# A change to a kernel

A Trainium2 kernel in raw Bass for eight cores. Each change is traced through the code before it is run; then its result is given, and at the end why.

## The inputs

From the reference program:

~~~python
kernel_name = 'mk_seq_preln_d1_jaxref_r2_bf8abe'
_drawn_inputs = setup_inputs
def setup_inputs(seed: int=0):
    np.random.seed(seed)
    _w = jnp.asarray
    def _L0_attn_setup():
        import jax, jax.numpy as jnp
        import numpy as np
        import math
        B, T, E, H = (4, 1024, 512, 16)
        D = E // H
        rng = jax.random.key(seed)
        k1, k2, k3, k4, k5 = jax.random.split(rng, 5)
        scale_w = 1.0 / math.sqrt(E)
        return {'query': jax.random.normal(k1, (B, T, E), jnp.float32), 'key': jax.random.normal(k2, (B, T, E), jnp.float32), 'value': jax.random.normal(k3, (B, T, E), jnp.float32), 'in_proj_weight': jax.random.normal(k4, (3 * E, E), jnp.float32) * scale_w, 'out_proj_weight': jax.random.normal(k5, (E, E), jnp.float32) * scale_w}
    _L0_attn_in = _L0_attn_setup()
    def _L0_ffn_setup():
        import jax, jax.numpy as jnp
        import numpy as np
        from jax import lax
        T, B, I, M, O = (128, 64, 512, 512, 512)
        def _xavier(key, shape):
            fan_out, fan_in = shape
            limit = float(np.sqrt(6.0 / (fan_in + fan_out)))
            return jax.random.uniform(key, shape, jnp.float32, -limit, limit)
        key = jax.random.key(seed)
        ks = jax.random.split(key, 9)
        x = jax.random.normal(ks[0], (T, B, I), jnp.float32)
        return {'x': x, 'wf': _xavier(ks[1], (M, I)), 'uf': _xavier(ks[2], (M, M)), 'bf': jnp.zeros((M,), jnp.float32), 'wi': _xavier(ks[3], (M, I)), 'ui': _xavier(ks[4], (M, M)), 'bi': jnp.zeros((M,), jnp.float32), 'wc': _xavier(ks[5], (M, I)), 'uc': _xavier(ks[6], (M, M)), 'bc': jnp.zeros((M,), jnp.float32), 'wo': _xavier(ks[7], (O, I)), 'uo': _xavier(ks[8], (O, M)), 'bo': jnp.zeros((O,), jnp.float32), 'in_c': jnp.zeros((M,), jnp.float32)}
    _L0_ffn_in = _L0_ffn_setup()
    _d = {'L0_attn_query': _L0_attn_in['query'], 'L0_attn_key': _L0_attn_in['key'], 'L0_attn_value': _L0_attn_in['value'], 'L0_attn_in_proj_weight': _L0_attn_in['in_proj_weight'], 'L0_attn_out_proj_weight': _L0_attn_in['out_proj_weight'], 'L0_ffn_wf': _L0_ffn_in['wf'], 'L0_ffn_uf': _L0_ffn_in['uf'], 'L0_ffn_bf': _L0_ffn_in['bf'], 'L0_ffn_wi': _L0_ffn_in['wi'], 'L0_ffn_ui': _L0_ffn_in['ui'], 'L0_ffn_bi': _L0_ffn_in['bi'], 'L0_ffn_wc': _L0_ffn_in['wc'], 'L0_ffn_uc': _L0_ffn_in['uc'], 'L0_ffn_bc': _L0_ffn_in['bc'], 'L0_ffn_wo': _L0_ffn_in['wo'], 'L0_ffn_uo': _L0_ffn_in['uo'], 'L0_ffn_bo': _L0_ffn_in['bo'], 'L0_ffn_in_c': _L0_ffn_in['in_c']}
    _x0 = _d['L0_attn_query']
    _d['L0_attn_query'] = jax.random.normal(jax.random.fold_in(jax.random.key(seed), 1), (8, 1024, 512), dtype=_x0.dtype)
    del _x0
    return _d
def setup_inputs(seed=0):
    import zlib
    import numpy as np
    out = dict(_drawn_inputs(seed))
    spreads = {'L0_ffn_bf': (0.0, 0.795),
     'L0_ffn_bi': (0.0, 0.713),
     'L0_ffn_bc': (0.0, 0.1),
     'L0_ffn_bo': (0.0, 0.1),
     'L0_ffn_in_c': (0.0, 0.8)}
    factors = {}
    for name, (base, spread) in spreads.items():
        noise = np.random.default_rng([zlib.crc32(name.encode()), seed]).standard_normal(out[name].shape)
        drawn = base * np.exp(spread * noise) if base else spread * noise
        out[name] = jnp.asarray(drawn.astype(out[name].dtype))
    for name, factor in factors.items():
        out[name] = (out[name] * factor).astype(out[name].dtype)
    return out
~~~

## The kernel

This version passes the check below. Parts that the changes do not touch are left out, as marked.

~~~python
from contextlib import ExitStack
import numpy as np
import concourse.bass as bass
from concourse import mybir
ALU = mybir.AluOpType
ACT = mybir.ActivationFunctionType
AX_X = mybir.AxisListType.X
F32 = mybir.dt.float32
F16 = mybir.dt.float16
BF16 = mybir.dt.bfloat16
U32 = mybir.dt.uint32
CORES = 8
P = 128
B, T, E = 8, 1024, 512
H, D = 16, 32
NQ = T // CORES
TT = T // P
# ... lines 18 to 24 left out
HL = 2
# ... lines 26 to 69 left out
          (1, 1): (("output_x", 5), ("output_x_copy", 5)), (1, 2): (("output_x", 6), ("output_x_copy", 6)), (1, 3): (("state_start",),), (1, 4): (("gate_x", 0, 0),),
          (1, 5): (("gate_x", 0, 1),)}
def unit_index(n, u):
    return n * UNITS + u
def normalisation():
    at = {}
    def put(unit, *step):
        at.setdefault(unit, []).append(step)
    for b in range(2, B):
        start = (b - 2) * NG * UNITS
        later = start + (THIRD_LATER if b == 2 else 0)
        chunks = THIRD_CHUNKS_AT if b == 2 else CHUNKS_AT
        for pair, unit in enumerate(THIRD_STATS_AT if b == 2 else STATS_AT):
            put(start + unit, "token_stats", b, pair)
        put(later + MOMENTS_OUT_AT, "token_moments", b)
        put(later + MOMENTS_IN_AT, "moments_in", b)
        for e, first in enumerate(chunks):
            put(start + (LOAD_FIRST_AT[e] if e < 2 else chunks[e - 2] + LOAD_AFTER), "load_chunk", b, e)
            for after, stage in CHUNK_STAGES:
                put(start + first + after, stage, b, e)
    return at
def timeline():
    steps = []
    def add(*step):
        steps.append(step)
    def keys(n, half):
        for part in range(2):
            add("keys", n, half, part)
    def second_batch(at):
        for stage, e in SECOND_AT.get(at, ()):
            add(stage, *(1, e)[:1 if e is None else 2])
    def weights(r):
        add("weight_tops", r)
        add("weight_split", r)
    add("first_loads")
    add("constants")
    def first_tiles(half, *stages):
# ... lines 107 to 169 stand in the diff
    for n in range(GROUPS):
        b, g = divmod(n, NG)
        for u in range(UNITS):
            if u or n + 2 >= GROUPS:
                add("scores", n, u)
            else:
                add("keys", n + 2, *KEYS_AT[0][0])
                add("scores", n, u)
            if u == 6 and n + 1 < GROUPS:
                add("max_parts", n + 1)
            if n == 0:
                second_batch(u)
            for step in later.get(unit_index(n, u), ()):
                add(*step)
            maxima = [("max_chunk", n + 1, k) for k in MAX_AT.get(u, ())] if n + 1 < GROUPS else []
            if (n, u) == (GROUPS - 3, 3):
                add("keys_low", GROUPS - 1, 1)
            for step in maxima[:1]:
                add(*step)
            if n + 2 < GROUPS:
                for half, part in KEYS_AT.get(u, ())[0 if u else 1:]:
                    add("keys", n + 2, half, part)
            if b + 1 < B:
                for k, part in VALUES_AT.get(u, ()):
                    add("values_in", b + 1, 2 * g + k, part)
                if (g, u) == (0, 7):
                    add("queries", b + 1)
            for step in maxima[1:]:
                add(*step)
            if u in (1, 3) and n + 2 < GROUPS and (n, u) != (GROUPS - 3, 3):
                add("keys_low", n + 2, u // 2)
            if u in (5, 7) and b + 1 < B:
                add("values_low", b + 1, 2 * g + u // 6)
            if (g, u) == (1, 0) and b + 1 < B:
                add("queries_low", b + 1)
            for stage, at in TAIL.items():
                if b and (g, u) == at:
# ... lines 207 to 266 left out
def work_uses():
    uses = {}
    for stage, *at in TIMELINE:
        if stage in ("first_turn", "queries", "max_rows", "heads_turn", "project_out", "ln2_turn", "output_x", "output_c",
                     "piece_reduce", "piece_scale") or \
                stage in ("keys", "values_in") and at[-1] == 1:
            key = (stage, *(at[:-1] if stage in ("keys", "values_in") else at))
# ... lines 274 to 277 left out
def build(nc, a):
    with ExitStack() as ctx:
# ... lines 280 to 325 left out
        token_moments = sb("token_moments", [P, 2, TT], F32)
# ... lines 327 to 358 left out
        xs_first = pt[:, :].bitcast(F32).rearrange("p (k e) -> p k e", k=TT)
        first_parts = v[:, 0:TT * HL * E].rearrange("p (t l e) -> p t l e", t=TT, l=HL)
# ... lines 361 to 368 left out
        zx_slots = [ks[:, slot * HG * T:slot * HG * T + B * E].bitcast(F32).rearrange("p (b e) -> p b e", b=B // 2)
                    for slot in ((GROUPS - 3) % K_SLOTS, (GROUPS - 2) % K_SLOTS)]
# ... lines 371 to 381 left out
        own = sem("own")
        xs_first_loaded, xt_first_loaded = slots("xs_first_loaded", TT // 2), slots("xt_first_loaded", EC)
        first_normed, first_high, first_low, first_turned = sem("first_normed"), sem("first_high"), slots("first_low"), slots("first_turned")
        xs_loaded, stats_done, var_done, eps_added = slots("xs_loaded"), sem("stats_done"), sem("var_done"), sem("eps_added")
        moments_done, moments_stored, moments_loaded = sem("moments_done"), sem("moments_stored"), sem("moments_loaded")
        xt_loaded, centered, scaled = slots("xt_loaded"), sem("centered"), sem("scaled")
        xn_high, xn_done = sem("xn_high"), sem("xn_done")
        w_loaded, w_top, w_all, w_scaled = slots("w_loaded", 4), sem("w_top"), sem("w_all"), sem("w_scaled")
        w_turned, w_row = sem("w_turned"), sem("w_row")
        w_in_place, w_high, w_done = sem("w_in_place"), sem("w_high"), sem("w_done")
        work_ready = sem("work_ready")
        k_high, k_done, k_stacked = sem("k_high"), sem("k_done"), sem("k_stacked")
        q_high, q_done, q_stacked = sem("q_high"), sem("q_done"), sem("q_stacked")
        v_high, v_done = sem("v_high"), sem("v_done")
        max_ready, max_read, max_split, max_in = sem("max_ready"), sem("max_read"), sem("max_split"), sem("max_in")
        scores_ready, exp_done, p_done, values_done = sem("scores_ready"), sem("exp_done"), sem("p_done"), sem("values_done")
        heads_copied, heads_normed = sem("heads_copied"), sem("heads_normed")
        parts_high, parts_done, turned_done = sem("parts_high"), sem("parts_done"), sem("turned_done")
        own_loaded, x1_done, x1_stored = sem("own_loaded"), sem("x1_done"), sem("x1_stored")
        var2_done, eps2_added, rstd2_done, x2_normed, x2_stored = sem("var2_done"), sem("eps2_added"), sem("rstd2_done"), sem("x2_normed"), sem("x2_stored")
        piece_loaded, piece_topped = slots("piece_loaded"), sem("piece_topped")
        ff_topped, ff_rowed, ff_scaled = sem("ff_topped"), sem("ff_rowed"), sem("ff_scaled")
        piece_high, piece_done, piece_stored = sem("piece_high"), sem("piece_done"), slots("piece_stored")
        w_gates_loaded, u_gates_loaded = slots("w_gates_loaded", GATES), slots("u_gates_loaded", GATES)
        w_out_loaded, u_out_loaded = sem("w_out_loaded"), sem("u_out_loaded")
        x2_loaded, x1_loaded = slots("x2_loaded", B), sem("x1_loaded")
        bo_loaded = sem("bo_loaded")
        z_ready, gates_done, c_done, zx_done = sem("z_ready"), sem("gates_done"), sem("c_done"), sem("zx_done")
        state_done, pre_done, h_done = sem("state_done"), sem("pre_done"), sem("h_done")
        out_done, out_stored = slots("out_done"), sem("out_stored")
        def bank_of(use):
            return WORK + use % WORK_BANKS
        def work(use):
            return ps[:, bank_of(use), :]
        def tokens_at(b, pair):
            return xs_first[:, 2 * pair:2 * pair + 2] if b < 2 else xs_v[:, pair % 2]
# ... lines 418 to 424 stand in the diff
            return (b - 1) * EC + e
        def turned_tile(t):
            return work(USE["first_turn", t]).bitcast(F16).rearrange("p (l e t) -> p l e t", l=HL, e=EC)
        def run(stages):
            for stage, *at in TIMELINE:
                if stage in stages:
                    stages[stage](*at)
        def values_until(n):
            return n * UNITS
        block = ctx.enter_context(nc.Block())
        @block.sync
        def _(sp):
            def load_tokens(b, pair):
                if b == 1:
                    for s in range(2):
                        sp.wait_ge(first_low[s], pair + 1)
                elif b and (b, pair) >= (2, 2):
                    sp.wait_ge(stats_done, b * TT + 2 * (pair - 1))
                tokens = a["x_nat"][b]
                if b == 0:
                    tokens = tokens.rearrange("p t e -> (p t) e").rearrange("(t p) e -> p t e", p=P)
                sp.dma_start(tokens_at(b, pair), tokens[:, 2 * pair:2 * pair + 2, :]
                             ).then_inc(xs_first_loaded[pair] if b < 2 else xs_loaded[pair % 2], 16)
            def load_chunk(b, e):
                if b > 1:
                    sp.wait_ge(xn_done, chunk_index(b, e) - 1)
                sp.dma_start(chunk_at(b, e), a["x_t"][b, e]
                             ).then_inc(xt_first_loaded[e] if b < 2 else xt_loaded[e % 2], 16)
            def load_piece(k):
                i = k % PIECES
                if k >= 2:
                    sp.wait_ge(piece_topped, min(k - 1, PIECES))
                if k - 2 >= PIECES:
# ... lines 458 to 466 stand in the diff
                sp.dma_start(c_start[:, :], a["c_start"]).then_inc(misc_loaded, 16)
                load_chunk(1, 0)
                load_chunk(1, 1)
                sp.dma_start(p32[:, 1, :, 0:OWN], a["mask_t"]).then_inc(mask_loaded, 16)
                sp.dma_start(piece[:, :], a["mask_q"]).then_inc(mask_loaded, 16)
            def first_low_(t):
                if t % 2:
                    load_tokens(1, t // 2)
            def weight_low(i):
                if i == 0:
                    sp.wait_ge(w_done, 1)
                    sp.dma_start(w_raw[3], a["w_att"][3]).then_inc(w_loaded[3], 16)
            def second_loads():
                sp.wait_ge(w_done, 2)
                load_chunk(1, 2)
                load_chunk(1, 3)
                load_tokens(2, 0)
                load_tokens(2, 1)
            def token_stats(b, pair):
                k = b * TT // 2 + pair + 2
                if b >= 2 and k < B * TT // 2:
                    load_tokens(*divmod(k, TT // 2))
            def moments_out(b):
                sp.wait_ge(moments_done, b + 2)
                sp.dma_start(moments_dram[b].rearrange("r (p t) -> p r t", t=TT), token_moments[:, :, :]
                             ).then_inc(moments_stored, 16)
            def moments_in(b):
                sp.wait_ge(moments_stored, 16 * b)
                if b > 1:
                    sp.wait_ge(scaled, chunk_index(b, 0))
                sp.dma_start(moments_v[:, :, :].rearrange("p r t -> p (r t)"),
                             moments_dram[b].rearrange("r t -> (r t)").partition_broadcast(P)).then_inc(moments_loaded, 16)
            def keys_low(n, half):
                if half == 0:
                    return
                sp.wait_ge(k_done, 2 * n + 2)
                if n >= K_SLOTS:
                    sp.wait_ge(scores_ready, unit_index(n - K_SLOTS + 1, 0))
                elif n == K_SLOTS - 1:
                    sp.wait_ge(w_done, 3)
# ... lines 507 to 539 left out
            def load_ff(part):
# ... lines 541 to 545 left out
                if part == 0:
                    sp.wait_ge(scaled, chunk_index(B, 0))
                    load("wo", w_out2, w_out_loaded)
                    sp.wait_ge(work_ready, USE["keys", (B - 1) * NG - 1, 1] + 1)
# ... lines 550 to 557 left out
                if part == 2:
                    sp.wait_ge(work_ready, USE["keys", GROUPS - 1, 1] + 1)
# ... lines 560 to 575 left out
            run({"first_loads": first_loads, "first_low": first_low_, "weight_low": weight_low,
                 "second_loads": second_loads, "token_stats": token_stats, "token_moments": moments_out,
                 "moments_in": moments_in, "load_chunk": load_chunk, "keys_low": keys_low,
# ... lines 579 to 583 left out
        def _(pe):
            def take(use):
# ... lines 586 to 588 left out
                if stage == "first_turn":
                    pe.wait_ge(first_turned[at[0] % 2], at[0] // 2 + 1)
                if stage == "keys":
# ... lines 592 to 610 left out
            def weight_tops(r):
# ... lines 612 to 652 left out
            def first_turn(t):
                use = USE["first_turn", t]
                take(use)
                pe.wait_ge(made, MADE_FIRST)
                pe.wait_ge(first_low[t % 2], t // 2 + 1)
                turn_parts(use, lambda l, e: first_parts[:, t, l, e * P:(e + 1) * P])
            def queries(b):
                use = USE["queries", b]
                take(use)
                pe.wait_ge(w_done, 2)
# ... lines 663 to 669 left out
            def keys(n, half, part):
                b, m = divmod(n, NG)
                use = USE["keys", n, half]
                if part == 0:
                    take(use)
                    pe.wait_ge(w_done, 1)
                xn_until(b, 2 * part + 1, (half + 1) * TT // 2)
                last = three_pass(work(use), lambda l, e: w_in_v[:, l, e, E + m * P:E + (m + 1) * P],
                                  lambda l, e: xn_v[:, b % 2, l, e, half * HALF:(half + 1) * HALF],
                                  part == 0, part == 1, range(2 * part, 2 * part + 2))
                if part == 1:
                    last.then_inc(work_ready, 1)
            def values_in(b, t, part):
                use = USE["values_in", b, t]
                if part == 0:
                    take(use)
                    pe.wait_ge(w_done, 3)
# ... lines 687 to 761 left out
            def project_out(b):
# ... lines 763 to 765 left out
                pe.wait_ge(w_done, 4)
# ... lines 767 to 785 left out
                               lambda l, e: x2[:, t, l, e, :], g == 0, False)
            def gate_c(t, m):
                pe.wait_ge(c_done, EC * (t + 1))
                for g in range(GATES):
                    if t == 0 and m == 0:
                        pe.wait_ge(u_gates_loaded[g], 16)
                    last = three_pass(gate_bank(m)[:, g * NQ:(g + 1) * NQ],
                                      lambda l, e: u_gates[g][:, l, e, m * P:(m + 1) * P],
                                      lambda l, e: c_parts[:, t % 2, l, e, :], False, g == GATES - 1)
                last.then_inc(z_ready, 1)
            def output_x(b):
                use = USE["output_x", b]
                take(use)
                pe.wait_ge(w_out_loaded, 16)
                pe.wait_ge(x2_loaded[b], 16)
                three_pass(work(use), lambda l, e: x2[:, b, l, e, :], lambda l, e: w_out2[:, l, e, :],
                           True, True).then_inc(work_ready, 1)
            def output_c():
                use = USE["output_c",]
                take(use)
                pe.wait_ge(u_out_loaded, 16)
                for e in range(EC):
                    pe.wait_ge(c_done, EC * B + e + 1)
                    last = three_pass(work(use), lambda l, e: c_parts[:, B % 2, l, e, :], lambda l, e: u_out2[:, l, e, :],
                                      True, True, (e,))
                last.then_inc(work_ready, 1)
            run({"first_turn": first_turn, "queries": queries, "keys": keys, "values_in": values_in, "max_chunk": max_chunk,
                 "max_rows": max_rows, "scores": scores, "values": values, "heads_turn": heads_turn,
                 "ln2_turn": ln2_turn, "project_out": project_out, "gate_x": gate_x, "gate_c": gate_c,
                 "output_x": output_x, "output_c": output_c, "weight_tops": weight_tops, "piece_reduce": piece_reduce,
                 "piece_scale": piece_scale})
        @block.scalar
        def _(act):
            def filled(use):
                act.wait_ge(work_ready, use + 1)
            def weight_split(r):
                act.wait_ge(w_scaled, r + 1)
# ... lines 823 to 829 stand in the diff
                                             ).then_inc(w_high, 1)
            def masks():
                act.wait_ge(misc_loaded, 32)
                for g in range(GATES):
                    nc.scalar.activation(gate_bias[:, g], bias[:, g], ACT.Copy, scale=SIGMOID_HALF[g])
                act.wait_ge(mask_loaded, 32)
                nc.scalar.activation(mask_t[:, :, :], p32[:, 1, :, 0:OWN], ACT.Copy).then_inc(masks_made, 1)
                nc.scalar.activation(mask_q[:, :], piece[:, :], ACT.Copy).then_inc(masks_made, 1)
            def first_high_(t):
                act.wait_ge(first_normed, t + 1)
                nc.scalar.activation(first_parts[:, t, 0], xs_first[:, t], ACT.Copy).then_inc(first_high, 1)
            def first_copy(t):
                if t % 2:
                    return
                filled(USE["first_turn", t])
                nc.scalar.activation(xn_v[:, 0, :, :, t * P:(t + 1) * P], turned_tile(t), ACT.Copy).then_inc(first_turned[0], 1)
            def chunk_high(b, e):
                k = chunk_index(b, e)
                act.wait_ge(scaled, k + 1)
                if b >= 2 and e == 0:
                    act.wait_ge(work_ready, USE["keys", (b - 1) * NG - 1, 1] + 1)
                nc.scalar.activation(xn_v[:, b % 2, 0, e], chunk_at(b, e), ACT.Copy).then_inc(xn_high, 1)
            def queries(b):
                filled(USE["queries", b])
                if b:
                    act.wait_ge(q_stacked, 16 * STACK_DMAS * b)
                nc.scalar.activation(qstage[:, 0], work(USE["queries", b]).rearrange("p (m q) -> p m q", m=NG),
                                     ACT.Copy).then_inc(q_high, 1)
            def keys(n, half, part):
                if part == 0:
                    return
                use = USE["keys", n, half]
                filled(use)
                if n and half == 0:
                    act.wait_ge(k_stacked, 16 * STACK_DMAS * n)
                nc.scalar.activation(kstage_v[:, 0, half * HALF:(half + 1) * HALF], work(use), ACT.Copy
                                     ).then_inc(k_high, 1)
            def values_in(b, t, part):
# ... lines 868 to 873 left out
                if b == 1 and t == 0:
                    act.wait_ge(w_done, 4)
# ... lines 876 to 938 left out
                act.wait_ge(z_ready, count + 1)
                if count >= 2:
                    act.wait_ge(c_done, EC + count - 1)
                for g in range(GATES):
                    last = nc.scalar.activation(gates[:, count % 2, g], ps[:, MAXB + m, g * NQ:(g + 1) * NQ], ACT.Tanh,
                                                bias=gate_bias[:, g, m:m + 1], scale=gate_scale[:, g:g + 1])
                last.then_inc(gates_done, 1)
            def output_x_copy(b):
                use = USE["output_x", b]
                filled(use)
                if b % (B // 2) == 0:
                    act.wait_ge(scores_ready, unit_index(GROUPS - 2 + b // (B // 2), 0))
                nc.scalar.activation(zx[b], work(use), ACT.Copy).then_inc(zx_done, 1)
            def output(b):
                act.wait_ge(pre_done, b + 1)
                if b >= 2:
                    act.wait_ge(out_done[b % 2], b // 2)
                nc.scalar.activation(h_out[:, b % 2], pre[:, b % 2], ACT.Tanh).then_inc(h_done, 1)
            run({"masks": masks, "first_high": first_high_, "first_copy": first_copy,
                 "weight_split": weight_split, "chunk_high": chunk_high, "queries": queries, "keys": keys,
                 "values_in": values_in, "max_rows": max_rows, "scores": scores, "heads_copy": heads_copy,
                 "heads_high": heads_high, "ln2_high": ln2_high, "heads_turn": heads_turn, "ln2_turn": ln2_turn,
                 "piece_high": piece_high_part, "gate_c": gate_c, "output_x_copy": output_x_copy, "output": output})
        @block.gpsimd
        def _(pool):
            def constants():
                nc.gpsimd.memset(eps[:, :], LN_EPS).then_inc(made, 1)
                nc.gpsimd.memset(power[:, :], -0.5).then_inc(made, 1)
                nc.gpsimd.memset(ident16[:, :], 0.0).then_inc(made, 1)
                nc.gpsimd.memset(identb[:, :], 0.0).then_inc(made, 1)
                nc.gpsimd.memset(mparts[:, :, :], 0.0).then_inc(made, 1)
                nc.gpsimd.memset(ones_row[:, :], 1.0).then_inc(made, 1)
                nc.gpsimd.memset(warm[:, :], 1.0).then_inc(made, 1)
                pool.wait_ge(made, 7)
                for tile in (ident16, identb):
                    nc.gpsimd.affine_select(out=tile[:, :], in_=tile[:, :], compare_op=ALU.not_equal, fill=1.0, base=0,
# ... lines 975 to 983 stand in the diff
                pool.wait_ge(made, MADE_SHIFTS[slot])
            def fill_probabilities():
                pool.wait_ge(stats_done, 2 * TT)
                nc.gpsimd.memset(pt[:, :].bitcast(F32), 0.0).then_inc(made, 1)
            def fill_ones(b):
                if b == 0:
                    pool.wait_ge(work_ready, USE["first_turn", TT - 1] + 1)
                else:
                    pool.wait_ge(xn_done, chunk_index(b + 1, 0))
                    pool.wait_ge(w_done, 4)
                nc.gpsimd.memset(v_v[:, b, :, :, 2 * D:VW], 1.0).then_inc(made, 1)
            def first_moments(half):
                some = slice(half * TT // 2, (half + 1) * TT // 2)
                pool.wait_ge(var_done, half + 1)
                pool.wait_ge(made, MADE_FIRST)
# ... lines 999 to 1015 stand in the diff
                pool.wait_ge(made, MADE_FIRST)
                nc.gpsimd.tensor_tensor(var_eps[:, :], token_moments[:, 1], eps[:, :], ALU.add).then_inc(eps_added, 1)
                pool.wait_ge(eps_added, b + 2)
                nc.gpsimd.tensor_tensor(token_moments[:, 1], var_eps[:, :], power[:, :], ALU.pow).then_inc(moments_done, 1)
            def center(b, e):
                if shared(b):
                    if e % 2 == 0:
                        return
                    pool.wait_ge(xt_first_loaded[e], 16)
                else:
                    pool.wait_ge(xt_loaded[e % 2], 16 * ((b - 2) * EC // 2 + e // 2 + 1))
                pool.wait_ge(moments_loaded, 16 * b)
                nc.gpsimd.tensor_tensor(chunk_at(b, e), chunk_at(b, e), moments_v[:, 0], ALU.subtract).then_inc(centered, 1)
            def remainder(b, e):
                k = chunk_index(b, e)
                if shared(b) and e % 2:
                    return
                pool.wait_ge(xn_high, k + 1)
                if k and (shared(b) or shared(b - 1)):
                    pool.wait_ge(xn_done, k)
                nc.gpsimd.tensor_tensor(xn_v[:, b % 2, 1, e], chunk_at(b, e), xn_v[:, b % 2, 0, e], ALU.subtract
                                        ).then_inc(xn_done, 1)
            def scores(n, u):
                count = unit_index(n, u)
                pool.wait_ge(exp_done, count + 1)
                nc.gpsimd.tensor_tensor(pt_v[:, u, 1, :, u * OWN:NQ], p32[:, count % 2, :, 0:NQ - u * OWN],
                                        pt_v[:, u, 0, :, u * OWN:NQ], ALU.subtract).then_inc(p_done, 1)
            def ln2_stats(b):
                pool.wait_ge(var2_done, b + 1)
                nc.gpsimd.tensor_tensor(var2_eps[:, :], mean_var2[:, 1:2], eps[:, 0:1], ALU.add).then_inc(eps2_added, 1)
                pool.wait_ge(eps2_added, b + 1)
                nc.gpsimd.tensor_tensor(rstd2[:, :], var2_eps[:, :], power[:, 0:1], ALU.pow).then_inc(rstd2_done, 1)
            def output(b):
                if b % 2:
                    return
# ... lines 1051 to 1057 stand in the diff
                 "ln2_stats": ln2_stats, "output": output})
        @block.vector
        def _(dve):
            links = [0]
            def after(instruction):
                instruction.then_inc(own, 1)
                links[0] += 1
                dve.wait_ge(own, links[0])
            def filled(use):
                dve.wait_ge(work_ready, use + 1)
            def power_of_two(out, value, least):
                after(nc.vector.tensor_scalar(out, value, least, None, ALU.max))
                after(nc.vector.tensor_scalar(out.bitcast(U32), out.bitcast(U32), EXPONENT, None, ALU.bitwise_and))
            def token_stats(b, pair):
                if b < 2:
                    dve.wait_ge(xs_first_loaded[pair], 16 * (b + 1))
                else:
                    dve.wait_ge(xs_loaded[pair % 2], 16 * ((b - 2) * TT // 4 + pair // 2 + 1))
                for j in range(2):
                    nc.vector.bn_stats(stats[:, 2 * pair + j], tokens_at(b, pair)[:, j]).then_inc(stats_done, 1)
            def moments_of(first, last):
                for t in range(first, last):
                    aggregated = nc.vector.bn_aggr(token_moments[:, :, t], stats[:, t])
                aggregated.then_inc(var_done, 1)
            def token_moments_(b):
                dve.wait_ge(stats_done, TT * (b + 1))
                if b > 1:
                    dve.wait_ge(moments_stored, 16 * (b - 1))
                moments_of(0, TT)
            def first_moments(half):
                dve.wait_ge(stats_done, (half + 1) * TT // 2)
                moments_of(half * TT // 2, (half + 1) * TT // 2)
            def first_normalise(t):
                dve.wait_ge(moments_done, t // (TT // 2) + 1)
# ... lines 1092 to 1101 stand in the diff
                    nc.vector.tensor_copy(xn_v[:, 0, :, :, t * P:(t + 1) * P], turned_tile(t)).then_inc(first_turned[1], 1)
            def weight_tops(r):
                first, last = ROUNDS[r]
                for i in range(first, last):
                    if i < 4:
                        dve.wait_ge(w_loaded[i], 16)
                        source = w_raw[i].rearrange("p e f -> p (e f)")
                    else:
                        dve.wait_ge(misc_loaded, 32)
                        source = c_start[:, :]
                    after(nc.vector.tensor_reduce(top[:, i:i + 1], source, AX_X, ALU.max, apply_absolute_value=True))
                    power_of_two(floor[:, i:i + 1], top[:, i:i + 1], 1e-15 if i < 4 else 1.0)
                nc.vector.tensor_copy(tops16[:, first:last], floor[:, first:last]).then_inc(w_top, 1)
                dve.wait_ge(w_turned, r + 1)
                nc.vector.tensor_reduce(row_top[:, first:last], ps[0:1, PVB, 0:(last - first) * P].rearrange("o (i p) -> o i p", p=P),
                                        AX_X, ALU.max).then_inc(w_row, 1)
            def weight_split(r):
                dve.wait_ge(w_all, r + 1)
                first, last = ROUNDS[r]
                some = slice(first, min(last, 4))
                spread = ps[:, PVB, SPREAD:SPREAD + 5]
                after(nc.vector.tensor_scalar(inv[:, some], spread[:, some], 1.0 / W_TOP, None, ALU.mult))
                if last == 5:
                    after(nc.vector.tensor_copy(inv[:, 4:5], spread[:, 4:5]))
                    after(nc.vector.reciprocal(scale[:, 4:5], inv[:, 4:5]))
                nc.vector.reciprocal(scale[:, some], inv[:, some]).then_inc(w_scaled, 1)
                dve.wait_ge(w_scaled, r + 1)
                if r == 1:
                    after(nc.vector.scalar_tensor_tensor(exp_scale[:, :], inv[:, 0:1], D ** -0.5, inv[:, 1:2],
                                                         ALU.mult, ALU.mult))
                if last == 5:
                    after(nc.vector.tensor_tensor(y_scale[:, :], inv[:, 2:3], inv[:, 3:4], ALU.mult))
            def weight_low(i):
# ... lines 1135 to 1141 stand in the diff
                if not shared(b) or e % 2:
                    return
                dve.wait_ge(xt_first_loaded[e], 16)
                dve.wait_ge(moments_loaded, 16 * b)
                after(nc.vector.tensor_tensor(chunk_at(b, e), chunk_at(b, e), moments_v[:, 0], ALU.subtract))
            def scale_chunk(b, e):
                if not shared(b):
                    dve.wait_ge(centered, EC // 2 + (b - 2) * EC + e + 1)
                elif e % 2:
                    dve.wait_ge(centered, e // 2 + 1)
                nc.vector.tensor_tensor(chunk_at(b, e), chunk_at(b, e), moments_v[:, 1], ALU.mult).then_inc(scaled, 1)
            def remainder(b, e):
                if not shared(b) or e % 2 == 0:
                    return
                k = chunk_index(b, e)
                dve.wait_ge(xn_high, k + 1)
                dve.wait_ge(xn_done, k)
                nc.vector.tensor_tensor(xn_v[:, b, 1, e], chunk_at(b, e), xn_v[:, b, 0, e], ALU.subtract).then_inc(xn_done, 1)
            def queries_low(b):
                dve.wait_ge(q_high, b + 1)
                nc.vector.tensor_tensor(qstage[:, 1], work(USE["queries", b]).rearrange("p (m q) -> p m q", m=NG),
                                        qstage[:, 0], ALU.subtract).then_inc(q_done, 1)
            def keys_low(n, half):
                cols = slice(half * HALF, (half + 1) * HALF)
                dve.wait_ge(k_high, 2 * n + half + 1)
                nc.vector.tensor_tensor(kstage_v[:, 1, cols], work(USE["keys", n, half]), kstage_v[:, 0, cols],
                                        ALU.subtract).then_inc(k_done, 1)
            def values_low(b, t):
                dve.wait_ge(v_high, b * TT + t + 1)
                nc.vector.tensor_tensor(v_v[:, b % 2, t, :, D:2 * D],
                                        work(USE["values_in", b, t]).rearrange("p (h d) -> p h d", h=H),
                                        v_v[:, b % 2, t, :, 0:D], ALU.subtract).then_inc(v_done, 1)
            def max_chunk(n, k):
                part, h = MAX_PIECES[k]
                half = int(part == "late")
                count = n * NMAX + k
                if count == 0:
# ... lines 1179 to 1185 left out
            def max_parts(n):
# ... lines 1187 to 1194 left out
                nc.vector.scalar_tensor_tensor(mparts[:, :, 3 * D + 1], mx[:, 0], -1.0 / SHIFT_ROW, mparts[:, :, 3 * D],
                                               ALU.mult, ALU.subtract).then_inc(max_split, 1)
# ... lines 1197 to 1205 left out
            def split(count):
                dve.wait_ge(parts_high, count)
                nc.vector.tensor_tensor(parts[:, 1], normed[:, :], parts[:, 0], ALU.subtract).then_inc(parts_done, 1)
# ... lines 1209 to 1225 left out
            def ln2_apply(b):
                dve.wait_ge(rstd2_done, b + 1)
                dve.wait_ge(parts_done, 2 * b + 1)
                nc.vector.tensor_scalar(normed[:, :], x1[:, :], mean_var2[:, 0:1], rstd2[:, 0:1], ALU.subtract, ALU.mult
# ... lines 1230 to 1254 left out
            def piece_low(i):
# ... lines 1256 to 1258 left out
                nc.vector.scalar_tensor_tensor(piece_parts[:, i % 2, 1], piece_v[:, k % 2], ff_scale[:, which:which + 1],
                                               piece_parts[:, i % 2, 0], ALU.mult, ALU.subtract).then_inc(piece_done, 1)
            def state_parts(m, slot):
                after(nc.vector.tensor_scalar(c_parts[:, slot, 0, m], c[:, m], scale[:, 4:5], None, ALU.mult))
                nc.vector.scalar_tensor_tensor(c_parts[:, slot, 1, m], c[:, m], scale[:, 4:5], c_parts[:, slot, 0, m],
                                               ALU.mult, ALU.subtract).then_inc(c_done, 1)
# ... lines 1265 to 1299 left out
            run({"first_moments": first_moments, "first_normalise": first_normalise, "first_low": first_low_,
                 "first_copy": first_copy, "token_stats": token_stats, "token_moments": token_moments_,
                 "weight_tops": weight_tops, "weight_split": weight_split, "weight_low": weight_low, "center": center,
                 "scale": scale_chunk, "remainder": remainder, "queries_low": queries_low, "keys_low": keys_low,
                 "values_low": values_low,
                 "max_chunk": max_chunk, "max_parts": max_parts, "heads_norm": heads_norm, "heads_low": heads_low,
# ... lines 1306 to 1353 left out
~~~

## The check

Each version is built for the chip and then run in the instruction-level simulator with its race detector on. The run must end, and the outputs must be finite and agree with the reference within bounds. A version can fail by a data race, a semaphore race, a deadlock, NaN or inf, wrong values, a read of memory that it has not written, or a refusal by the build. The simulator fills memory that was never written with NaN and refuses most reads of bytes that still belong to an earlier tile.

## Change 1, to the kernel above

~~~diff
--- before.py
+++ after.py
@@ -107,63 +107,64 @@
         for t in range(half * TT // 2, (half + 1) * TT // 2):
             for stage in stages:
                 add(stage, t)
-    weights(0)
     add("token_stats", 0, 0)
     add("token_stats", 0, 1)
     add("first_moments", 0)
-    add("token_stats", 0, 2)
     first_tiles(0, "first_normalise", "first_high")
+    weights(0)
     first_tiles(0, "first_low")
     add("weight_low", 0)
+    add("token_stats", 0, 2)
     add("token_stats", 0, 3)
     add("first_moments", 1)
+    add("shift_rows", 1)
     first_tiles(0, "first_turn", "first_copy")
+    keys(0, 0)
+    add("weight_tops", 1)
     first_tiles(1, "first_normalise", "first_high")
-    keys(0, 0)
+    add("weight_split", 1)
     first_tiles(1, "first_low")
+    add("weight_low", 1)
+    first_tiles(1, "first_turn", "first_copy")
     add("keys_low", 0, 0)
-    first_tiles(1, "first_turn", "first_copy")
     add("fill_ones", 0)
-    weights(1)
     keys(0, 1)
+    add("weight_tops", 2)
+    add("weight_split", 2)
     add("keys_low", 0, 1)
-    add("weight_low", 1)
-    weights(2)
     add("queries", 0)
-    add("weight_tops", 3)
+    add("weight_low", 2)
+    add("shift_rows", 2)
+    for pair in range(TT // 2):
+        add("token_stats", 1, pair)
+    add("token_moments", 1)
     add("queries_low", 0)
+    add("moments_in", 1)
     add("masks")
     add("second_loads")
-    add("weight_low", 2)
-    add("shift_rows", 2)
     keys(1, 0)
     keys(1, 1)
-    add("token_stats", 1, 0)
-    add("token_stats", 1, 1)
+    add("weight_tops", 3)
+    add("weight_split", 3)
     add("keys_low", 1, 0)
+    add("fill_probabilities")
     for t in range(TT):
         if t:
             add("values_low", 0, t - 1)
+        if t == 6:
+            add("max_parts", 0)
         second_batch(t - TT)
         for part in range(2):
             add("values_in", 0, t, part)
         if t == TT - 1:
             add("max_rows", 0)
         if t == 0:
-            add("token_stats", 1, 2)
-            add("token_stats", 1, 3)
-            add("token_moments", 1)
-            add("moments_in", 1)
             add("keys_low", 1, 1)
-            add("fill_probabilities")
         if t == 3:
-            add("weight_split", 3)
             add("weight_low", 3)
         if 2 <= t <= 4:
             add("max_chunk", 0, 2 * (t - 2))
             add("max_chunk", 0, 2 * (t - 2) + 1)
-        if t == 6:
-            add("max_parts", 0)
     add("values_low", 0, TT - 1)
     later = normalisation()
     tops, splits, lows = list(range(PIECES)), list(range(PIECES)), []
@@ -418,7 +419,7 @@
         def chunk_at(b, e):
             return xt_second[:, e - 2] if b == 1 and e >= 2 else xt_v[:, e % 2]
         def by_gpsimd(i):
-            return i in (0, 3)
+            return i > 0
         def shared(b):
             return b == 1
         def chunk_index(b, e):
@@ -458,9 +459,11 @@
                     sp.wait_ge(piece_done, k - 1 - PIECES)
                 sp.dma_start(piece_v[:, k % 2], a["w_ff"][i // EC, i % EC]).then_inc(piece_loaded[k % 2], 16)
             def first_loads():
+                load_tokens(0, 0)
+                load_tokens(0, 1)
                 sp.dma_start(w_raw[0], a["w_att"][0]).then_inc(w_loaded[0], 16)
-                for pair in range(TT // 2):
-                    load_tokens(0, pair)
+                load_tokens(0, 2)
+                load_tokens(0, 3)
                 for i in (1, 2):
                     sp.dma_start(w_raw[i], a["w_att"][i]).then_inc(w_loaded[i], 16)
                 sp.dma_start(bias[:, :, :], a["bias"]).then_inc(misc_loaded, 16)
@@ -823,7 +826,7 @@
                 for i in range(ROUNDS[r][0], min(ROUNDS[r][1], 4)):
                     if by_gpsimd(i):
                         nc.scalar.activation(w_raw[i], w_raw[i], ACT.Copy, scale=scale[:, i:i + 1]).then_inc(w_in_place, 1)
-                        act.wait_ge(w_in_place, i // 3 + 1)
+                        act.wait_ge(w_in_place, i)
                         nc.scalar.activation(w_parts[i][:, 0], w_raw[i], ACT.Copy).then_inc(w_high, 1)
                     else:
                         nc.scalar.activation(w_parts[i][:, 0], w_raw[i], ACT.Copy, scale=scale[:, i:i + 1]
@@ -975,9 +978,10 @@
                                             pattern=[[-1, P]], channel_multiplier=1).then_inc(made, 1)
                 nc.gpsimd.tensor_tensor(warm[:, :], warm[:, :], power[:, 0:1], ALU.pow).then_inc(made, 1)
                 shift_rows(0)
-                shift_rows(1)
             def shift_rows(slot):
                 pool.wait_ge(made, MADE_SHIFTS[slot] - 1)
+                if slot == 1:
+                    pool.wait_ge(moments_done, 2)
                 if slot == 2:
                     pool.wait_ge(w_done, 3)
                 nc.gpsimd.memset(ks_v[3 * D:P, slot], SHIFT_ROW).then_inc(made, 1)
@@ -999,17 +1003,10 @@
                 nc.gpsimd.tensor_tensor(var_eps[:, some], token_moments[:, 1, some], eps[:, some], ALU.add).then_inc(eps_added, 1)
                 pool.wait_ge(eps_added, half + 1)
                 nc.gpsimd.tensor_tensor(token_moments[:, 1, some], var_eps[:, some], power[:, some], ALU.pow).then_inc(moments_done, 1)
-            def first_low_(t):
-                if t % 2:
-                    return
-                pool.wait_ge(first_high, t + 1)
-                nc.gpsimd.tensor_tensor(first_parts[:, t, 1], xs_first[:, t], first_parts[:, t, 0], ALU.subtract
-                                        ).then_inc(first_low[0], 1)
             def weight_low(i):
                 if by_gpsimd(i):
                     pool.wait_ge(w_high, i + 1)
-                    if i:
-                        pool.wait_ge(w_done, i)
+                    pool.wait_ge(w_done, i)
                     nc.gpsimd.tensor_tensor(w_parts[i][:, 1], w_raw[i], w_parts[i][:, 0], ALU.subtract).then_inc(w_done, 1)
             def token_moments_(b):
                 pool.wait_ge(var_done, b + 2)
@@ -1051,7 +1048,7 @@
                 pool.wait_ge(x1_loaded, 16)
                 pool.wait_ge(h_done, b + 1)
                 nc.gpsimd.tensor_tensor(x1_all[:, b], x1_all[:, b], h_out[:, b % 2], ALU.add).then_inc(out_done[0], 1)
-            run({"constants": constants, "first_moments": first_moments, "first_low": first_low_,
+            run({"constants": constants, "first_moments": first_moments,
                  "fill_probabilities": fill_probabilities, "fill_ones": fill_ones, "weight_low": weight_low,
                  "shift_rows": shift_rows,
                  "token_moments": token_moments_, "center": center, "remainder": remainder, "scores": scores,
@@ -1092,10 +1089,9 @@
                 nc.vector.tensor_scalar(xs_first[:, t], xs_first[:, t], token_moments[:, 0, t:t + 1], token_moments[:, 1, t:t + 1],
                                         ALU.subtract, ALU.mult).then_inc(first_normed, 1)
             def first_low_(t):
-                if t % 2:
-                    dve.wait_ge(first_high, t + 1)
-                    nc.vector.tensor_tensor(first_parts[:, t, 1], xs_first[:, t], first_parts[:, t, 0], ALU.subtract
-                                            ).then_inc(first_low[1], 1)
+                dve.wait_ge(first_high, t + 1)
+                nc.vector.tensor_tensor(first_parts[:, t, 1], xs_first[:, t], first_parts[:, t, 0], ALU.subtract
+                                        ).then_inc(first_low[t % 2], 1)
             def first_copy(t):
                 if t % 2:
                     filled(USE["first_turn", t])
@@ -1135,7 +1131,6 @@
                 if by_gpsimd(i):
                     return
                 dve.wait_ge(w_high, i + 1)
-                dve.wait_ge(w_done, i)
                 nc.vector.scalar_tensor_tensor(w_parts[i][:, 1], w_raw[i], scale[:, i:i + 1], w_parts[i][:, 0],
                                                ALU.mult, ALU.subtract).then_inc(w_done, 1)
             def center(b, e):
~~~

### Trace

1. Diff inventory.
 - Timeline: `weights(0)` moves behind the first normalised tiles. `shift_rows 1` becomes its own step. Rounds 1 to 3 of the weights move. `first_turn`/`first_copy` of tiles 4..7 now stand before `keys_low 0 0`. Stats of batch 1, `token_moments`, `moments_in`, `fill_probabilities` and `max_parts 0` move.
 - `by_gpsimd`: from (0, 3) to 1, 2, 3.
 - SP `first_loads`: tokens 0 and 1 go before w_raw[0].
 - ACT: the `w_in_place` wait becomes `i`.
 - Pool: `shift_rows(1)` leaves `constants` and gains a `moments_done` wait; `first_low_` is removed; `weight_low` always waits on `w_done`.
 - DVE: `first_low_` takes every tile; `weight_low` drops its `w_done` wait.

2. Weight route. Does `w_in_place` count correctly? ACT increments it once each for i = 1, 2, 3 and waits for 1, 2, 3, so each wait covers its own in-place scale. For i = 0, DVE waits `w_high` 1, then computes `w_raw[0]*scale - high`. ACT used the same scale, and w_raw[0] is not altered in place. `w_done`: DVE gives 1 without a wait, and nothing precedes it. Pool then waits for 1, 2, 3 before giving 2, 3, 4. The removed DVE wait would have been for zero. These counts close.

3. Removed Pool `first_low_`. Its wait was `first_high, t + 1`, and DVE now makes it for all t. The increments go to `first_low[t % 2]`, so each semaphore reaches 4. PE waits `t // 2 + 1`; SP waits `pair + 1` on both before refilling xs_first. The consumers match.

4. First loads. Batch 0 tokens have no guard and every transfer keeps its own semaphore, so reordering does not change the waits. Batch 1 stats wait for 32 on `xs_first_loaded[pair]`. Those loads follow the `first_low` waits on SP, and DVE has issued those lows earlier.

5. `made` counts. Constants give 7, the two selects 9, the pow 10, `shift_rows(0)` 11. Then shift 1 gives 12, `fill_ones(0)` 13, shift 2 gives 14, `fill_probabilities` 15. The old order of these increments is the same, so MADE_SHIFTS still fits. Pool's `first_moments(0)` waits for MADE_FIRST, now ahead of shift 1. If that constant were 12, Pool would stop there. Its definition is left out, so this rests open. The wait `moments_done, 2` in shift 1 follows `first_moments(1)` on Pool and is met.

6. `moments_in(1)` now precedes `second_loads` on SP, whose wait was `w_done, 2`. Could the moments land on weights still being read? It waits `moments_stored`, which follows `moments_done` 3 from Pool. Pool reaches `token_moments_` only after `shift_rows(2)`, which waits `w_done, 3`. The order is therefore stronger than before.

7. Work banks. `work_uses` numbers uses in timeline order. Old order: first_turn 0..3 are uses 0..3, keys(0,0) is 4, first_turn 4..7 are 5..8, keys(0,1) is 9, queries(0) is 10. New order gives the same numbers. The bank is `WORK + use % WORK_BANKS`, so use 4's bank returns at use 4 + WORK_BANKS.

8. Who frees use 4? Both ACT `keys` and DVE `keys_low(0, 0)` read `work(USE["keys", n, half])`, and the latter gives `k_done` 1. PE's `take` has a printed branch `if stage == "keys":` whose wait is left out; freeing this bank safely requires the DVE read to have ended. Before the change, DVE met keys_low(0,0) before the copies of tiles 5 and 7. Now it meets `first_copy(5)` and `first_copy(7)` first.

9. Run by hand. `first_copy(7)` on DVE does `filled(USE["first_turn", 7])`, that is `work_ready >= 9`, so it needs all PE uses through 8.
 - Four banks: use 8 takes use 4's bank. PE waits for `k_done` 1; DVE waits for `work_ready` 9; keys_low(0,0) sits behind DVE's wait.
 - Three banks: use 7, first_turn(6), stops PE instead. DVE still waits for 9.
 - Two banks: use 6, first_turn(5), stops PE, and DVE waits for 7 in `first_copy(5)`.
 - Five or more banks: use 9 or a later one is the first to need it, and no cycle forms.

10. How many banks can there be? WORK_BANKS is not printed. PSUM has 8 banks per partition, by the Trainium skill's PSUM page. PVB needs one, and scores and the maxima need their own. The gates use `MAXB + m` for several m, and `gate_x 0 0` and `gate_x 0 1` run in the tail before the rest, which suggests two max banks. With PV one and scores at least one, at most four remain. That is an inference, but five would need single buffering almost everywhere.

11. Other new orders against banks. keys(1,1) is use 12. DVE `weight_tops(3)` waits `w_turned` 4 from PE behind it and stands before keys_low(1,0). With two banks use 12 needs use 10, freed by queries_low, which is earlier on DVE. No cycle there. `weight_tops(2)` follows use 9 on PE and precedes keys_low(0,1) on DVE; use 9 needs only uses 8 or earlier, which brings back only the case of step 9.

12. `fill_probabilities` overwrites the bytes of xs_first and waits `stats_done, 2*TT` = 16, met when batch 1's last stats have read them. `max_parts(0)` stays behind the chunks of t = 2..4 and before `max_rows`. Both close.

13. Weighing. The weight counts, the split of lows and the moments order hold. The one place where a needed release was moved behind a wait on its own consumer is keys_low(0,0) after the copies of tiles 5 and 7. With two to four work banks, PE and DVE wait on each other on every schedule, before any output. The MADE_FIRST question could only add another hang. A hang is forecast, with the bank count as the remaining uncertainty.

Verdict before the run: it deadlocks (chance of passing: 24 in 100).

### Result

The version deadlocked.

~~~text
DeadlockException: Deadlock detected!
simulate(): machine quiescent with 25 timeline(s) still parked — deadlock:
  core 0 I-11220: parked on SemWait { wait: SyncWait { sync_type: semaphore, id: 145, ant_name: Some("work_ready"), wait_mode: sem_ge_imm, wait_value: Some(8), wait_reg: None }, receive_overhead_ns: 8 }
  core 0 I-1205: parked on SemWait { wait: SyncWait { sync_type: semaphore, id: 147, ant_name: Some("k_done"), wait_mode: sem_ge_imm, wait_value: Some(1), wait_reg: None }, receive_overhead_ns: 12 }
  core 0 I-13490: parked on SemWait { wait: SyncWait { sync_type: semaphore, id: 145, ant_name: Some("work_ready"), wait_mode: sem_ge_imm, wait_value: Some(9), wait_reg: None }, receive_overhead_ns: 35 }
[cut]
~~~

## Trying a fix

Step 9 found this fault, in its three-bank case. PE's `k_done` 1 is the release of use 4 that use 7, `first_turn(6)`, needs; `work_ready` 8 is ACT's `first_copy(6)`, and DVE's `first_copy(7)`, which stands before `keys_low(0, 0)`, waits for 9. That order has to be turned back.

~~~diff
--- before.py
+++ after.py
@@ -126,6 +126,6 @@
     first_tiles(1, "first_low")
     add("weight_low", 1)
+    add("keys_low", 0, 0)
     first_tiles(1, "first_turn", "first_copy")
-    add("keys_low", 0, 0)
     add("fill_ones", 0)
     keys(0, 1)
~~~

DVE now needs only `k_high` 1, which ACT gives after use 4, so `k_done` 1 comes before any copy of tiles 4 to 7. Use numbers and semaphore totals stay. With three banks, uses 9 to 15 need uses 6 to 12, each read earlier on ACT or DVE. A left-out alias under the moved weight rounds, batch 1 stats or fills could still show as a race that the hang hid. Chance of passing: 85 in 100.

The patched version passed the check.

The pass confirms that moving `keys_low(0, 0)` cures the cycle; nothing ran on a chip. The rest of the change stays. Three banks and the release in `take` rest on left-out lines, and the waits for 8 and 9 on printed order; Pool's `fill_ones(0)` also waits for 9. The forecast's "before any copy of tiles 4 to 7" is false: ACT's `first_copy(4)` waits only for use 5, not for `k_done` 1.

## Why change 1 failed

Each engine runs its stages in timeline order, so a read that frees a work bank must not stand behind a wait for the next use of this bank, or for any use that PE fills after that one. Here DVE waits for use 8, which PE fills only after use 7, the one that needs the bank of use 4. Before the change, `add("keys_low", 0, 0)` stood ahead of the copies of tiles 4 to 7.

A chip would hang too (not run). The Trainium skill's page on debugging hangs lists an unsatisfiable set of semaphore waits as a cause, and its PSUM page calls the ScalarE and VectorE queues strict FIFO.

The trace in hindsight. The forecast of a deadlock was right, and by the real cause. Steps 7 to 9 decided it; the three-bank line of step 9 fits the parked waits.

One step is false. Step 6 says "The order is therefore stronger than before", but in the old timeline `shift_rows(2)`, with its wait for `w_done, 3`, also preceded `token_moments_` on Pool, so that order was already there.

Step 10 rested on a guess about left-out bank constants; the result points to three banks, within its bound of four. Step 8 rested on the left-out `keys` branch of `take`; the parked wait on `k_done` supports its reading. The MADE_FIRST doubt of step 5 is settled: the patched version passes with the same constant. The trace named no second fault for certain, and none showed once the first was cured.

To carry over. When steps of a shared timeline move, list for each reused PSUM bank the step that frees it, and check that on its engine it does not stand behind a wait for the use that takes that bank again, or for anything that the filling engine does only after that use.
